# A change to a kernel

A Trainium2 kernel in raw Bass. Each change is traced through the code before it is run; then its result is given, and at the end why.

## The kernel

This version passes the check below. Parts that the changes do not touch are left out, as marked.

~~~python
from contextlib import ExitStack
import numpy as np
import concourse.bass as bass
from concourse import mybir
F32 = mybir.dt.float32
F32R = mybir.dt.float32r
BF16 = mybir.dt.bfloat16
ALU = mybir.AluOpType
ACT = mybir.ActivationFunctionType
AX = mybir.AxisListType
P = 128
NF4 = np.array([-1.0, -0.6961928009986877, -0.5250730514526367, -0.39491748809814453,
                -0.28444138169288635, -0.18477343022823334, -0.09105003625154495, 0.0,
                0.07958029955625534, 0.16093020141124725, 0.24611230194568634,
                0.33791524171829224, 0.44070982933044434, 0.5626170039176941,
                0.7229568362236023, 1.0], dtype=np.float32)
BOUNDS = (NF4[:-1] + NF4[1:]) * np.float32(0.5)
LEVELS = len(BOUNDS)
QBLOCK = 64
EPS = 1e-5
TINY = 1.2e-38
STEEP = float(2.0 ** 64)
def level_bound(i):
    b = BOUNDS[i]
    return float(b if NF4[i + 1] > 0 else np.nextafter(b, np.float32(2.0), dtype=np.float32))
def layer_kernel(nc, x, wq, bq, wk, bk, wv, bv, w1, w2, w3, out):
    B, S, E = x.shape
    T = B * S
    KC = E // P
    H, D = 32, 16
    HID = w1.shape[0]
    NJ = -(-HID // P)
    HLAST = HID - (NJ - 1) * P
    Q4 = 4
    BK, TB = 512, 256
    NBK, NHB = T // BK, T // TB
    TI, GI = TB // Q4, 16
    NG = TI // GI
    GG = NHB * NG
    DV = D + 1
    MV = Q4 * DV
    Q_RUNS = ((0, 3), (0, 2), (0, 1))
    K_RUNS = ((0, 3), (1, 2), (2, 1))
    KS = D * 6
    TS = TB + 16
    GROUPS = [range(0, 4), range(4, 8), range(8, NJ)]
    NJG = 4
    STEPS = [(g, b, j) for g in range(len(GROUPS)) for b in range(NBK) for j in GROUPS[g]]
    NS = len(STEPS)
    BLOCK_OF = [g * NBK + b for g, b, _ in STEPS]
    LAST_STEP = [max(s for s in range(NS) if BLOCK_OF[s] == n) for n in range(3 * NBK)]
    FIRST_STEP = [min(s for s in range(NS) if BLOCK_OF[s] == n) for n in range(3 * NBK)]
    def rows_of(j):
        return HLAST if j == NJ - 1 else P
    UNITS = []
    for g, js in enumerate(GROUPS):
        UNITS += [("w", g, j) for j in js] + [("t", g, t) for t in range(2)]
    NU = len(UNITS)
    NU0 = len(GROUPS[0]) + 2
    def valid(g):
        return min(HID, P * (GROUPS[g][-1] + 1)) - P * GROUPS[g][0]
    def even_width(g):
        return -(-valid(g) // QBLOCK) * QBLOCK
    def odd_width(g):
        return -(-(valid(g) + QBLOCK // 2) // QBLOCK) * QBLOCK
    def width(u):
        kind, g, _ = UNITS[u]
        return 2 * E if kind == "w" else even_width(g) + odd_width(g)
    def parts_of(u):
        kind, _, j = UNITS[u]
        return rows_of(j) if kind == "w" else P
    WMAX = max(width(u) for u in range(NU))
    NBMAX = WMAX // QBLOCK
    NY = 3
    NQK, NV, NPV = 6, 4, 4
    TV = TI + 8
# ... lines 77 to 79 left out
    qk_d = nc.dram_tensor("qk_parts", [2, NHB, 3 * E, TS], BF16, kind="Internal").ap()
    v_d = nc.dram_tensor("v_blocks", [NHB, E, TB], F32, kind="Internal").ap()
    dq_d = nc.dram_tensor("dequantised", [NU, P, WMAX], F32, kind="Internal").ap()
    x1_d = nc.dram_tensor("x1_parts", [NBK, P, 2, KC, BK], F32, kind="Internal").ap()
    LV_P = [1, 1, 1, 1, 1, 1, 1, 1, 1, 2, 2, 2] * NBK
    LV_P[:4] = [0, 1, 1, 1]
    LV_A = [2] * GG
    for b in range(NBK - 1):
        LV_A[8 * b + 10:8 * b + 13] = [1, 1, 1]
    LV_F = [(2, 3)] * (8 * NJG) + [(0, 0)] * (NS - 8 * NJG)
    TURNS = [("w", 0, c) for c in range(KC)] + [("x", 0, c) for c in range(KC)]
# ... lines 91 to 95 left out
    HEADS = [range(0, 7), range(7, 14), range(14, 21), range(21, 28), range(28, 32)]
    CT_AT, XT_AT, MOMENTS_AT, NORM_AT, F_AT = {}, {}, {}, {}, {}
    for b in range(NBK - 1):
        for k in range(len(HEADS)):
            CT_AT.setdefault(8 * b + 10 + k // 2, []).append(("ct", b, k))
        MOMENTS_AT[8 * b + 12] = b
        NORM_AT[8 * b + 13] = b
        for c in range(KC):
            XT_AT.setdefault(8 * b + 14 + c // 2, []).append(("xt", b, c))
    LATE = {8 * b + 8 + k: 8 * b + 13 for b in range(NBK - 1) for k in range(2)}
    CONTEXT_AT = {}
    for G in range(GG):
        CONTEXT_AT.setdefault(max(G + 3, LATE.get(G, 0)), []).append(G)
    for G in range(GG):
        TURNS += CT_AT.get(G, []) + XT_AT.get(G, [])
    T_UNITS = [u for u in range(NU0) if UNITS[u][0] == "t"]
    W_UNITS = [u for u in range(NU0) if UNITS[u][0] == "w"]
# ... lines 113 to 116 left out
    F_TURNS = {0: [("xt", NBK - 1, 0), ("xt", NBK - 1, 1)], 1: [("xt", NBK - 1, 2), ("xt", NBK - 1, 3)]}
    done = 0
    finished = []
    for at, n in enumerate(LV_P + LV_A + [sum(p) for p in LV_F]):
        done += n
        while len(finished) < NU and done >= LEVELS * (len(finished) + 1):
            finished.append(at - len(LV_P) - len(LV_A))
    assert len(finished) == NU and finished[NU0 - 1] < -4
    RELOAD_AT = {}
    at = 2
    for u in range(NU0, NU):
        g = UNITS[u][1]
        at = max(at, finished[u] + 2, NBK * NJG + 2 if g == 2 else 0)
        if len(F_TURNS.get(at, [])) >= 2:
            at += 1
        F_TURNS[at] = [("f", u, s) for s in range(2)]
        RELOAD_AT.setdefault(max(finished[u] + 1, 0 if g == 1 else NBK * NJG + 1), []).append(u)
    for s in range(NS):
        TURNS += F_TURNS.get(s, [])
    TURN = {key: n for n, key in enumerate(TURNS)}
    HIGH = {key: n for n, key in enumerate(k for k in TURNS if k[0] != "ct")}
    with ExitStack() as both, ExitStack() as proj, ExitStack() as att:
        def sb(name, shape, dt, stack=both):
            return stack.enter_context(nc.sbuf_tensor(name, shape, dt))
        def sem(name):
            return both.enter_context(nc.semaphore(name))
        def bank(name, n):
            return both.enter_context(nc.psum_tensor(name, [P, n, 512], F32))
        ident = sb("ident", [P, P], F32)
        bias = sb("bias", [P, 3, KC], F32)
        bound_b = sb("bound_b", [P, LEVELS], F32)
        half_neg = sb("half_neg", [P, Q4], F32)
        st6 = sb("st6", [P, Q4, 6], F32)
        mv = sb("mv", [P, Q4, 2], F32)
        ve = sb("ve", [P, Q4], F32)
        rstd = sb("rstd", [P, Q4], F32)
        nmr = sb("nmr", [P, Q4], F32)
        crec = sb("crec", [P, 2, 7 * Q4], F32)
        smax = sb("smax", [P, 2, GI], F32)
        nf_max = sb("nf_max", [P, 2, NBMAX], F32)
        nf_den = sb("nf_den", [P, NBMAX], F32)
        nf_rec = sb("nf_rec", [P, NBMAX], F32)
        part = sb("part", [P, T // P, E], F32)
        nf_w = sb("nf_w", [P, 2, WMAX], F32)
        nf_acc = sb("nf_acc", [P, WMAX], F32)
        nf_st = sb("nf_st", [P, WMAX], F32)
        nf_y = sb("nf_y", [P, NY, WMAX], F32)
        w_hl = [sb(f"w_hl{i}", [P, 2, KC, E], F32R, proj) for i in range(3)]
        x_hl = [sb(f"x_hl{i}", [P, 2, KC, BK], F32R, proj) for i in range(2)]
        qk_p = sb("qk_p", [P, NQK, 3, BK + TS - TB], BF16, proj)
        qk_r = sb("qk_r", [P, 3, BK], F32, proj)
        v_t = sb("v_t", [P, NV, BK], F32, proj)
        room = sb("room", [P, 2200], F32, proj)
        wst = sb("wst", [P, 2, KC, E], F32, proj)
        proj.close()
        st_0 = [sb(n, [KS, H, TS], BF16, att) for n in ("q_st0", "k_st0")]
        st_1 = [sb(n, [KS, H, TS], BF16, att) for n in ("q_st1", "k_st1")]
        stacks = (st_0, st_1)
        ctx = sb("ctx", [MV, H, P], F32, att)
        prob = sb("prob", [P, 2, GI, H], F32, att)
        probT = sb("probT", [P, 2, GI, H], F32, att)
        y_tmp = sb("y_tmp", [P, 7 * Q4 * D], F32, att)
        x1_st = sb("x1_st", [P, 2, 2, BK], F32R, att)
        v_bd_1 = sb("v_bd_1", [P, MV, TV], F32, att)
        v_bd_0 = sb("v_bd_0", [P, MV, TV], F32, att)
        v_bd = (v_bd_0, v_bd_1)
        att.close()
        f1_la = sb("f1_la", [P, 2, KC, NJG * P], F32R)
        f3_la = sb("f3_la", [P, NJG, E], F32R)
        f3_ha = sb("f3_ha", [P, NJG, E], F32R)
# ... lines 187 to 199 left out
        s_ident = sem("s_ident")
        s_const = sem("s_const")
        s_vzero = sem("s_vzero")
        s_pad = sem("s_pad")
        s_x = [sem(f"s_xin{b}") for b in range(NBK)]
        s_w = [sem(f"s_win{i}") for i in range(3)]
        s_bias = sem("s_bias")
        s_tr = sem("s_tr")
        s_th = sem("s_th")
        s_tl = sem("s_tl")
# ... lines 210 to 231 left out
        s_ve = sem("s_ve")
        s_rstd = sem("s_rstd")
# ... lines 234 to 239 left out
        s_nrec = sem("s_nrec")
        s_nnorm = sem("s_nnorm")
        s_ny = sem("s_ny")
        s_nacc = sem("s_nacc")
        s_dq = sem("s_dq")
        s_dst = sem("s_dst")
# ... lines 246 to 262 left out
        s_out = sem("s_out")
        def wait(eng, s, value):
            if value > 0:
                eng.wait_ge(s, value)
        def of_slot(n, slot, slots):
            return (n - slot + slots - 1) // slots
        def parts_stored(eng, tiles):
            for r in range(NQK):
                wait(eng, s_stq[r], 32 * of_slot(tiles, r, NQK))
        def values_stored(eng, tiles):
            for r in range(NV):
                wait(eng, s_stv[r], 16 * of_slot(tiles, r, NV))
        def x1_stored(eng, b):
            for r in range(2):
                eng.wait_ge(s_stx[r], 16 * 2 * (b + 1))
        def slot_of(i, part):
            return part if i == 0 else 2 - part
        def psum_free(eng, tau):
            b, k = divmod(tau, 3 * KC)
            if k < 2 * KC:
                eng.wait_ge(s_qr, 2 * KC * b + k + 1)
            else:
                eng.wait_ge(s_vev, KC * b + k - 2 * KC + 1)
        def down_over(eng, step):
            n = BLOCK_OF[step]
            if step == LAST_STEP[n]:
                eng.wait_ge(s_sum, Q4 * (n + 1))
            else:
                eng.wait_ge(s_down, step + 1 - n)
        def blocks(t):
            return t.rearrange("p (b k) -> p b k", k=QBLOCK)
        def turn_bank(key):
            return ps_t[:, TURN[key] % 2]
        def turn_shape(key):
            kind, u, s = key
# ... lines 298 to 311 left out
        def cols(b, e=None):
            return slice(Q4 * b, Q4 * b + Q4)
        block = both.enter_context(nc.Block())
        @block.sync
        def _(sp):
            loaded = [0]
            def load_x(b):
                for e in range(2):
                    sp.dma_start(part[TI * e:TI * e + TI, cols(b)],
                                 xf[BK * b + TB * e:BK * b + TB * e + TB, :].rearrange("(q i) f -> i q f", q=Q4)
                                 ).then_inc(s_x[b], 16)
            def load_unit():
                u = loaded[0]
                if u == NU:
                    return
                loaded[0] += 1
                kind, g, k = UNITS[u]
                wait(sp, s_ny, LEVELS * (u - 1))
                if kind == "w":
                    for w in range(2):
                        sp.dma_start(nf_w[0:parts_of(u), u % 2, E * w:E * w + E],
                                     (w1, w2)[w][P * k:P * k + parts_of(u), :]).then_inc(s_nld[u % 2], 16)
                else:
                    rows = w3_pairs[P * k:P * k + P]
                    first, n, odd = P * GROUPS[g][0], even_width(g), odd_width(g)
                    sp.dma_start(nf_w[:, u % 2, 0:n], rows[:, first:first + n]).then_inc(s_nld[u % 2], 16)
                    first += HID - QBLOCK // 2
                    sp.dma_start(nf_w[:, u % 2, n:n + odd], rows[:, first:first + odd]).then_inc(s_nld[u % 2], 16)
            def levels(n, state=[0]):
                state[0] += n
                while loaded[0] < NU and state[0] >= LEVELS * (loaded[0] - 1):
                    load_unit()
            def store_unit(u):
                sp.wait_ge(s_dq, u + 1)
                sp.dma_start(dq_d[u, 0:parts_of(u), 0:width(u)], nf_st[0:parts_of(u), 0:width(u)]).then_inc(s_dst, 16)
            stored = [0]
            def store_units(slot):
                while stored[0] < NU and finished[stored[0]] < slot:
                    store_unit(stored[0])
                    stored[0] += 1
            def reload(u):
                kind, g, k = UNITS[u]
                sp.wait_ge(s_dst, 16 * (u + 1))
                if kind == "w":
                    at = P * (k - GROUPS[g][0])
                    for w in range(2):
                        sp.dma_start(f1[g % 2][1][0:parts_of(u), w, :, at:at + P].bitcast(F32),
                                     dq_d[u, 0:parts_of(u), E * w:E * w + E].rearrange("p (c k) -> p c k", c=KC)
                                     ).then_inc(s_rld[u], 16)
                else:
                    for r, first in enumerate((0, even_width(g) + QBLOCK // 2)):
                        home = f3[g % 2][1][:, :, TB * k + P * r:TB * k + P * r + P].bitcast(F32)
                        whole = valid(g) // P
                        sp.dma_start(home[:, 0:whole], dq_d[u, :, first:first + P * whole].rearrange(
                            "p (j h) -> p j h", h=P)).then_inc(s_rld[u], 16)
                        if valid(g) % P:
                            sp.dma_start(home[:, whole, 0:valid(g) % P],
                                         dq_d[u, :, first + P * whole:first + valid(g)]).then_inc(s_rld[u], 16)
            def load_stack(i, hb):
                stack, runs, s_ld = stacks[hb % 2][i], (Q_RUNS, K_RUNS)[i], (s_ldq, s_ldk)[i][hb % 2]
                row = 0
                for first, n in runs:
                    sp.dma_start(stack[row:row + D * n].rearrange("r h t -> r (h t)"),
                                 qk_d[i, hb, first * E:(first + n) * E].rearrange("(r h) t -> r (h t)", h=H)
                                 ).then_inc(s_ld, 16)
                    row += D * n
            def load_v(hb):
                for q in range(Q4):
                    sp.dma_start(v_bd[hb % 2][32 * q:32 * q + 32, DV * q:DV * q + D, 0:TI],
                                 v_d[hb].rearrange("(d t) s -> t d s", d=D)[:, :, TI * q:TI * q + TI]
                                 ).then_inc(s_ldv[hb % 2], 16)
# ... lines 383 to 391 left out
            sp.wait_ge(s_pad, 1)
            for tau in range(3 * KC * NBK + 1):
                b, k = divmod(tau - 1, 3 * KC)
                if tau and k < 2 * KC:
                    i, m = divmod(k, KC)
                    n = 2 * KC * b + k
                    sp.wait_ge(s_ql, n + 1)
                    for e in range(2):
                        sp.dma_start(qk_d[i, 2 * b + e].rearrange("(a f) t -> f a t", a=3)[P * m:P * m + P],
                                     qk_p[:, n % NQK, :, TB * e:TB * e + TS]).then_inc(s_stq[n % NQK], 16)
                elif tau:
                    m = k - 2 * KC
                    n = KC * b + m
                    sp.wait_ge(s_vev, n + 1)
                    sp.dma_start(v_d[2 * b:2 * b + 2, P * m:P * m + P].rearrange("e f t -> f e t"),
                                 v_t[:, n % NV].rearrange("p (e t) -> p e t", e=2)).then_inc(s_stv[n % NV], 16)
                store_units(tau - len(LV_P) - len(LV_A))
                if tau < len(LV_P):
                    levels(LV_P[tau])
# ... lines 411 to 415 left out
            values_stored(sp, KC)
            sp.wait_ge(s_vzero, 1 + Q4)
            load_v(0)
            load_stack(0, 1)
            load_stack(1, 1)
            for G in range(GG):
# ... lines 422 to 424 left out
                if g == 1 and hb + 1 < NHB:
                    if hb:
                        sp.wait_ge(s_pv, NG * hb)
                    else:
                        sp.wait_ge(s_vzero, 2 + 2 * Q4)
                    values_stored(sp, KC * ((hb + 1) // 2 + 1))
                    load_v(hb + 1)
                if g == 3 and hb + 2 < NHB:
# ... lines 433 to 435 left out
                    load_stack(1, hb + 2)
                if G == GG - NG:
                    sp.wait_ge(s_score, GG - NG)
                    for u in T_UNITS + W_UNITS:
                        reload(u)
                for key in XT_AT.get(G, []):
                    _, b, c = key
                    sp.wait_ge(s_tl, TURN[key] + 1)
                    sp.dma_start(x1_d[b, :, :, c], x1_st[:, c % 2].bitcast(F32)).then_inc(s_stx[c % 2], 16)
            def load_x1(n):
                if n == 0:
                    sp.wait_ge(s_score, GG)
                elif n == 1:
                    sp.wait_ge(s_tr, TURN[("ct", NBK - 1, len(HEADS) - 1)] + 1)
                else:
                    sp.wait_ge(s_up, LAST_STEP[n - 2] + 1)
                x1_stored(sp, n % NBK)
                sp.dma_start(x1_hl[n % 2][:].bitcast(F32), x1_d[n % NBK]).then_inc(s_ldx[n % 2], 16)
            def store_out(b, q):
                sp.wait_ge(s_o, Q4 * b + q + 1)
                for e in range(2):
                    t0 = BK * b + TB * e + TI * q
                    sp.dma_start(of[t0:t0 + TI, :], part[TI * e:TI * e + TI, Q4 * b + q]).then_inc(s_out, 16)
            load_x1(0)
            load_x1(1)
            for s in range(NS):
                g, b, j = STEPS[s]
                store_units(s)
                levels(sum(LV_F[s]))
                if s == 0:
                    sp.wait_ge(s_pv, GG)
                if s == NBK * NJG + 1:
                    sp.wait_ge(s_sum, Q4 * NBK)
                for u in RELOAD_AT.get(s, []):
                    reload(u)
                for key in F_TURNS.get(s, []):
                    if key[0] == "xt":
                        _, bb, c = key
                        sp.wait_ge(s_tl, TURN[key] + 1)
                        sp.dma_start(x1_d[bb, :, :, c], x1_st[:, c % 2].bitcast(F32)).then_inc(s_stx[c % 2], 16)
                n = BLOCK_OF[s]
                if s == LAST_STEP[n] and n + 2 < 3 * NBK:
                    load_x1(n + 2)
                if g == 2 and b and s == FIRST_STEP[n] + 1:
                    for q in range(Q4):
                        store_out(b - 1, q)
            for q in range(Q4):
                store_out(NBK - 1, q)
            sp.wait_ge(s_out, 16 * 2 * Q4 * NBK)
        @block.gpsimd
        def _(pool):
            pool.memset(qk_p[:, :, :, BK:], 0.0).then_inc(s_pad, 1)
            pool.memset(ident[:], 0.0).then_inc(s_ident, 1)
            pool.wait_ge(s_ident, 1)
            pool.affine_select(out=ident[:], in_=ident[:], compare_op=ALU.not_equal, fill=1.0, base=0,
                               pattern=[[-1, P]], channel_multiplier=1).then_inc(s_ident, 1)
            for i in range(LEVELS):
                pool.memset(bound_b[:, i:i + 1], -level_bound(i) * STEEP).then_inc(s_const, 1)
            pool.memset(half_neg[:], -0.5).then_inc(s_const, 1)
            pool.wait_ge(s_tr, TURN[("w", 2, KC - 1)] + 1)
            for slot in range(2):
                if slot:
                    pool.wait_ge(s_vzero, 1 + Q4)
                    pool.wait_ge(s_ql, 2 * KC * NBK)
                    parts_stored(pool, 2 * KC * NBK)
                    values_stored(pool, KC * NBK)
                pool.memset(v_bd[slot][:], 0.0).then_inc(s_vzero, 1)
                pool.wait_ge(s_vzero, (1 + Q4) * slot + 1)
                for q in range(Q4):
                    pool.memset(v_bd[slot][32 * q:32 * q + 32, DV * q + D], 1.0).then_inc(s_vzero, 1)
            for b in range(NBK):
                pool.wait_ge(s_ve, b + 1)
                pool.wait_ge(s_const, LEVELS + 1)
                pool.tensor_tensor(rstd[:], ve[:], half_neg[:], ALU.pow).then_inc(s_rstd, 1)
            for n in range(Q4 * NBK):
                q = n % Q4
                pool.wait_ge(s_ve2, n + 1)
                wait(pool, s_o, n - Q4 + 1)
                pool.tensor_tensor(rstd[:, q:q + 1], ve[:, q:q + 1], half_neg[:, 0:1], ALU.pow).then_inc(s_rstd2, 1)
        @block.scalar
        def _(act):
            level = [0]
            def steep(n):
                for at in range(level[0], min(level[0] + n, LEVELS * NU)):
                    u, i = divmod(at, LEVELS)
                    p, w = parts_of(u), width(u)
                    if i == 0:
                        act.wait_ge(s_nnorm, u + 1)
                    wait(act, s_nacc, at - NY + 1)
                    act.activation(nf_y[0:p, at % NY, 0:w], nf_w[0:p, u % 2, 0:w], ACT.Identity,
                                   bias=bound_b[0:p, i:i + 1], scale=STEEP).then_inc(s_ny, 1)
                level[0] = min(level[0] + n, LEVELS * NU)
            def high(key):
                act.wait_ge(s_tr, TURN[key] + 1)
                kind, k, c = key
                if kind == "w":
                    dst, src = w_hl[k][:, 0, c], turn_bank(key)
                elif kind == "x":
# ... lines 534 to 536 left out
                elif kind == "xt":
                    wait(act, s_stx[c % 2], 16 * (2 * k + c // 2))
                    dst, src = x1_st[:, c % 2, 0], turn_bank(key)
                else:
# ... lines 541 to 543 left out
                    if g == 0:
                        act.wait_ge(s_score, GG)
                    elif g == 1:
                        x1_stored(act, NBK - 1)
# ... lines 548 to 550 left out
            def part_high(n):
                b, k = divmod(n, 2 * KC)
                i, m = divmod(k, KC)
                tau = 3 * KC * b + k
                act.wait_ge(s_proj, tau + 1)
                wait(act, s_stq[n % NQK], 32 * (n // NQK))
                act.activation(qk_p[:, n % NQK, slot_of(i, 0), 0:BK], ps_p[:, tau % 3], ACT.Identity,
                               bias=bias[:, i, m:m + 1]).then_inc(s_qh, 1)
            def part_middle(n):
                i = n % (2 * KC) // KC
                act.wait_ge(s_qr, n + 1)
                act.activation(qk_p[:, n % NQK, slot_of(i, 1), 0:BK], qk_r[:, n % 3], ACT.Copy).then_inc(s_qm, 1)
            def value(n):
                b, m = divmod(n, KC)
                tau = 3 * KC * b + 2 * KC + m
                act.wait_ge(s_proj, tau + 1)
                wait(act, s_stv[n % NV], 16 * (n // NV))
                act.activation(v_t[:, n % NV], ps_p[:, tau % 3], ACT.Identity, bias=bias[:, 2, m:m + 1]
                               ).then_inc(s_vev, 1)
            def exp(G):
                act.wait_ge(s_ssub, G + 1)
                act.activation(prob[:, G % 2], prob[:, G % 2], ACT.Exp, scale=1.0 / float(np.sqrt(np.float32(D)))
                               ).then_inc(s_exp, 1)
            def context(G):
                hb, g = divmod(G, NG)
                b, e = divmod(hb, 2)
                act.wait_ge(s_pv, G + 1)
                if e == 0 and g == 0 and b:
                    act.wait_ge(s_tr, TURN[("ct", b - 1, len(HEADS) - 1)] + 1)
                at = TI * e + GI * g
                act.activation(ctx[:, :, at:at + GI],
                               ps_p[0:MV, (G + 3) % NPV].rearrange("p (i h) -> p h i", h=H), ACT.Copy
                               ).then_inc(s_ctx, 1)
            def norm_1(b):
                act.wait_ge(s_nmr, b + 1)
                for q in range(Q4):
                    t = part[:, Q4 * b + q]
                    act.activation(t, t, ACT.Identity, bias=nmr[:, q:q + 1], scale=rstd[:, q:q + 1]
                                   ).then_inc(s_x1, 1)
            def norm_2(b, q):
                act.wait_ge(s_nmr2, Q4 * b + q + 1)
                t = part[:, Q4 * b + q]
                act.activation(t, t, ACT.Identity, bias=nmr[:, q:q + 1], scale=rstd[:, q:q + 1]).then_inc(s_o, 1)
            def load_w(i):
                w = (wq, wk, wv)[i].rearrange("(h m q) e -> q h m e", m=KC, q=Q4)
                for q in range(Q4):
                    act.dma_start(wst[32 * q:32 * q + 32, i % 2], w[q]).then_inc(s_w[i], 16)
# ... lines 598 to 602 left out
            for c in range(KC):
                high(("x", 0, c))
            act.wait_ge(s_const, LEVELS + 1)
            act.wait_ge(s_bias, 16 * 3 * Q4)
            for tau in range(3 * KC * NBK):
# ... lines 608 to 643 left out
            for s in range(NS):
# ... lines 645 to 647 left out
                if s == 0:
                    act.wait_ge(s_y, len(HEADS) * NBK)
                wait(act, s_hl, s - 1)
                act.activation(silu[0:rows, s % 2], ps_s[0:rows, 0], ACT.Silu).then_inc(s_silu, 1)
                steep(LV_F[s][0])
# ... lines 653 to 665 left out
        def _(pe):
            def three(dst, wh, wl, rh, rl, start, stop):
                pe.matmul(dst, wh, rh, start=start, stop=False)
                pe.matmul(dst, wh, rl, start=False, stop=False)
                return pe.matmul(dst, wl, rh, start=False, stop=stop)
            def turn(key):
                n = TURN[key]
                wait(pe, s_tl, n - 1)
                kind, k, c = key
                dst = turn_bank(key)
# ... lines 676 to 692 left out
                else:
                    u, s = k, c
                    kind, g, k = UNITS[u]
                    pe.wait_ge(s_rld[u], 64 if kind == "t" and valid(g) % P else 32)
                    if kind == "w":
                        rows, jj = rows_of(k), k - GROUPS[g][0]
# ... lines 699 to 701 left out
                    else:
                        for a, j in enumerate(GROUPS[g][2 * s:2 * s + 2]):
                            src = f3[g % 2][1][:, 2 * s + a, TB * k:TB * k + TB].bitcast(F32)
                            for r in range(2):
                                t = pe.transpose(dst[0:rows_of(j), TB * a + P * r:TB * a + P * r + P],
                                                 src[:, P * r:P * r + rows_of(j)], ident[:])
                t.then_inc(s_tr, 1)
            def project(tau):
                b, k = divmod(tau, 3 * KC)
                i, m = divmod(k, KC)
                if tau >= 3:
                    psum_free(pe, tau - 3)
                if k == 0:
                    pe.wait_ge(s_th, HIGH[("x", b, KC - 1)] + 1)
                    pe.wait_ge(s_tl, TURN[("x", b, KC - 1)] + 1)
                if b == 0 and m == 0:
                    pe.wait_ge(s_th, HIGH[("w", i, KC - 1)] + 1)
                    pe.wait_ge(s_tl, TURN[("w", i, KC - 1)] + 1)
                w, xx = w_hl[i], x_hl[b % 2]
                for c in range(KC):
# ... lines 722 to 724 left out
            def scores(G):
                hb, g = divmod(G, NG)
                if g == 0:
                    pe.wait_ge(s_ldq[hb % 2], 16 * 3 * (hb // 2 + 1))
                    pe.wait_ge(s_ldk[hb % 2], 16 * 3 * (hb // 2 + 1))
                wait(pe, s_ssub, G - 1)
                q_st, k_st = stacks[hb % 2]
                for i in range(GI):
# ... lines 733 to 737 left out
            def values(G):
                hb, g = divmod(G, NG)
                if G == 0:
                    pe.wait_ge(s_vev, KC * NBK)
                if g == 0:
                    pe.wait_ge(s_ldv[hb % 2], 16 * Q4 * (hb // 2 + 1))
                pe.wait_ge(s_probT, G + 1)
                wait(pe, s_ctx, G - NPV + 1)
                for i in range(GI):
                    t = pe.matmul(ps_p[0:MV, (G + 3) % NPV, i * H:(i + 1) * H], v_bd[hb % 2][:, :, g * GI + i],
                                  probT[:, G % 2, i], start=True, stop=True)
                t.then_inc(s_pv, 1)
            def gate_up(s):
# ... lines 751 to 754 left out
                if b == 0:
                    last = ("f", UNITS.index(("w", g, j)), 1)
                    pe.wait_ge(s_th, HIGH[last] + 1)
                    pe.wait_ge(s_tl, TURN[last] + 1)
                xx = x1_hl[n % 2]
                for w, s_done in enumerate((s_gate, s_up)):
                    if s == 0:
                        pe.wait_ge(s_ssub, GG)
                    wait(pe, (s_silu, s_hid)[w], s)
                    fh, fl = (t[:, w, :, jj * P:jj * P + rows] for t in f1[g % 2])
                    for c in range(KC):
# ... lines 766 to 768 left out
            def down(s):
# ... lines 770 to 772 left out
                pe.wait_ge(s_hl, s + 1)
                if b == 0 and s == FIRST_STEP[n]:
                    last = ("f", UNITS.index(("t", g, 1)), 1)
                    pe.wait_ge(s_th, HIGH[last] + 1)
                    pe.wait_ge(s_tl, TURN[last] + 1)
                if s == 0:
                    pe.wait_ge(s_ctx, GG)
                fh, fl = (t[0:rows, jj] for t in f3[g % 2])
                for q in range(Q4):
                    if s == FIRST_STEP[n]:
                        wait(pe, s_drain, Q4 * (n - 1) + q + 1)
                    hh, hl = (hid_hl[0:rows, s % 2, a, q * P:(q + 1) * P] for a in range(2))
                    t = three(ps_p[:, q], hh, hl, fh, fl, s == FIRST_STEP[n], s == LAST_STEP[n])
# ... lines 786 to 792 left out
            for c in range(KC):
                turn(("x", 0, c))
            for tau in range(3 * KC * NBK):
                b, k = divmod(tau, 3 * KC)
                i, m = divmod(k, KC)
                if b == 0 and i < 2:
                    turn(("w", i + 1, m))
                elif b + 1 < NBK and i == 2:
                    turn(("x", b + 1, m))
                project(tau)
            for G in range(GG):
                scores(G)
                for key in CT_AT.get(G, []):
# ... lines 806 to 808 left out
                for key in XT_AT.get(G, []):
                    turn(key)
            values(GG - 2)
            for key in TAIL_1:
                turn(key)
            values(GG - 1)
            for key in TAIL_2:
                turn(key)
            for k in range(len(HEADS)):
                turn(("ct", NBK - 1, k))
            for key in TAIL_3:
                turn(key)
            for s in range(NS):
                gate_up(s)
                for key in F_TURNS.get(s, []):
                    turn(key)
                if s:
                    down(s - 1)
            down(NS - 1)
        @block.vector
        def _(dve):
            level = [0]
            def biggest(u):
                p, w = parts_of(u), width(u)
                dve.wait_ge(s_nld[u % 2], 32 * (u // 2 + 1))
                dve.tensor_reduce(nf_max[0:p, u % 2, 0:w // QBLOCK], blocks(nf_w[0:p, u % 2, 0:w]), AX.X, ALU.max,
                                  apply_absolute_value=True).then_inc(s_nmax, 1)
            def denominator(u):
                p, nb = parts_of(u), width(u) // QBLOCK
                dve.wait_ge(s_nmax, u + 1)
                dve.tensor_scalar(nf_den[0:p, 0:nb], nf_max[0:p, u % 2, 0:nb], TINY, None, ALU.max
                                  ).then_inc(s_nden, 1)
            def reciprocal(u):
                p, nb = parts_of(u), width(u) // QBLOCK
                dve.wait_ge(s_nden, u + 1)
                dve.reciprocal(nf_rec[0:p, 0:nb], nf_den[0:p, 0:nb]).then_inc(s_nrec, 1)
            def normalise(u):
                p, w = parts_of(u), width(u)
                dve.wait_ge(s_nrec, u + 1)
                v = blocks(nf_w[0:p, u % 2, 0:w])
                dve.tensor_tensor(v, v, nf_rec[0:p, 0:w // QBLOCK].unsqueeze(2).to_broadcast(
                    [p, w // QBLOCK, QBLOCK]), ALU.mult).then_inc(s_nnorm, 1)
            def scale(u):
                p, w = parts_of(u), width(u)
                dve.wait_ge(s_nacc, LEVELS * (u + 1))
                wait(dve, s_dst, 16 * u)
                dve.tensor_tensor(blocks(nf_st[0:p, 0:w]), blocks(nf_acc[0:p, 0:w]),
                                  nf_max[0:p, u % 2, 0:w // QBLOCK].unsqueeze(2).to_broadcast(
                                      [p, w // QBLOCK, QBLOCK]), ALU.mult).then_inc(s_dq, 1)
            BEFORE = {9: biggest, 10: denominator, 11: reciprocal, 12: normalise}
            def lift(n):
                for at in range(level[0], min(level[0] + n, LEVELS * NU)):
                    u, i = divmod(at, LEVELS)
                    p, w = parts_of(u), width(u)
                    acc, y = nf_acc[0:p, 0:w], nf_y[0:p, at % NY, 0:w]
                    dve.wait_ge(s_ny, at + 1)
                    if i == 0:
                        wait(dve, s_dq, u)
                        dve.tensor_scalar(acc, y, float(NF4[1]), float(NF4[0]), ALU.min, ALU.max
                                          ).then_inc(s_nacc, 1)
                    else:
                        dve.wait_ge(s_nacc, at)
                        dve.scalar_tensor_tensor(out=acc, in0=y, scalar=float(NF4[i + 1]), in1=acc,
                                                 op0=ALU.min, op1=ALU.max).then_inc(s_nacc, 1)
                    if i in BEFORE and u + 1 < NU:
                        BEFORE[i](u + 1)
                    if i == LEVELS - 1:
                        scale(u)
                level[0] = min(level[0] + n, LEVELS * NU)
            def low(key):
                dve.wait_ge(s_th, HIGH[key] + 1)
                kind, k, c = key
                src = turn_bank(key)
                if kind == "w":
                    hi, lo = w_hl[k][:, 0, c], w_hl[k][:, 1, c]
                elif kind == "x":
                    hi, lo = x_hl[k % 2][:, 0, c], x_hl[k % 2][:, 1, c]
                elif kind == "xt":
                    hi, lo = x1_st[:, c % 2, 0], x1_st[:, c % 2, 1]
                else:
                    src, (hi, lo) = turn_shape(key)
                dve.tensor_tensor(lo, src, hi.bitcast(F32), ALU.subtract).then_inc(s_tl, 1)
            def part_rest(n):
                b, k = divmod(n, 2 * KC)
                i, m = divmod(k, KC)
                dve.wait_ge(s_qh, n + 1)
                dve.scalar_tensor_tensor(out=qk_r[:, n % 3], in0=ps_p[:, (3 * KC * b + k) % 3],
                                         scalar=bias[:, i, m:m + 1], in1=qk_p[:, n % NQK, slot_of(i, 0), 0:BK],
                                         op0=ALU.add, op1=ALU.subtract).then_inc(s_qr, 1)
            def part_low(n):
                i = n % (2 * KC) // KC
                dve.wait_ge(s_qm, n + 1)
                dve.tensor_tensor(qk_p[:, n % NQK, slot_of(i, 2), 0:BK], qk_r[:, n % 3], qk_p[:, n % NQK, slot_of(i, 1), 0:BK],
                                  ALU.subtract).then_inc(s_ql, 1)
            def scores_of(G):
                return ps_s[:, G % 2].rearrange("p (i t) -> p i t", t=H)
            def highest(G):
                dve.wait_ge(s_score, G + 1)
                dve.tensor_reduce(smax[:, G % 2], scores_of(G), AX.X, ALU.max).then_inc(s_smax, 1)
            def shift(G):
                dve.wait_ge(s_smax, G + 1)
                dve.tensor_tensor(prob[:, G % 2], scores_of(G), smax[:, G % 2].unsqueeze(2).to_broadcast([P, GI, H]),
                                  ALU.subtract).then_inc(s_ssub, 1)
            def swap(G):
                dve.wait_ge(s_exp, G + 1)
                wait(dve, s_pv, G - 1)
                dve.transpose(probT[:, G % 2].rearrange("p i h -> p (i h)"),
                              prob[:, G % 2].rearrange("p i h -> p (i h)")).then_inc(s_probT, 1)
            def add_context(key):
                _, b, k = key
                hs = HEADS[k]
                n, h = len(HEADS) * b + k, len(hs)
                dve.wait_ge(s_tr, TURN[key] + 1)
                src = turn_bank(key)[:, 0:h * MV].rearrange("p (h q d) -> p h q d", q=Q4, d=DV)
                rec = crec[:, k % 2, 0:h * Q4].rearrange("p (h q) -> p h q", q=Q4)
                dve.reciprocal(rec, src[:, :, :, D]).then_inc(s_crec, 1)
                dve.wait_ge(s_crec, n + 1)
                tmp = y_tmp[:, 0:h * Q4 * D].rearrange("p (h q d) -> p h q d", q=Q4, d=D)
                dve.tensor_tensor(tmp, src[:, :, :, 0:D], rec.unsqueeze(3).to_broadcast([P, h, Q4, D]), ALU.mult
                                  ).then_inc(s_tl, 1)
                dve.wait_ge(s_tl, TURN[key] + 1)
                y = part[:, cols(b), D * hs[0]:D * (hs[-1] + 1)].rearrange("p q (h d) -> p h q d", d=D)
                dve.tensor_tensor(y, y, tmp, ALU.add).then_inc(s_y, 1)
            def moments(b):
                dve.wait_ge(s_y, len(HEADS) * (b + 1))
                for q in range(Q4):
                    dve.bn_stats(st6[:, q], part[:, Q4 * b + q]).then_inc(s_bn, 1)
                for q in range(Q4):
                    dve.wait_ge(s_bn, Q4 * b + q + 1)
                    dve.bn_aggr(mv[:, q], st6[:, q]).then_inc(s_mv, 1)
                dve.wait_ge(s_mv, Q4 * (b + 1))
                dve.tensor_scalar(ve[:], mv[:, :, 1], EPS, None, ALU.add).then_inc(s_ve, 1)
            def mean_shift(b):
                dve.wait_ge(s_rstd, b + 1)
                dve.scalar_tensor_tensor(out=nmr[:], in0=mv[:, :, 0], scalar=-1.0, in1=rstd[:],
                                         op0=ALU.mult, op1=ALU.mult).then_inc(s_nmr, 1)
            for c in range(KC):
                low(("w", 0, c))
            for c in range(KC):
                low(("x", 0, c))
            for step in (biggest, denominator, reciprocal, normalise):
                step(0)
            dve.wait_ge(s_bias, 16 * 3 * Q4)
            for tau in range(3 * KC * NBK):
                b, k = divmod(tau, 3 * KC)
                i, m = divmod(k, KC)
                if b == 0 and i < 2:
                    low(("w", i + 1, m))
                elif b + 1 < NBK and i == 2:
                    low(("x", b + 1, m))
                if i < 2:
                    n = 2 * KC * b + k
                    part_rest(n)
                    if k:
                        part_low(n - 1)
                elif m == 0:
                    part_low(2 * KC * b + 2 * KC - 1)
                lift(LV_P[tau])
            for G in range(GG):
                highest(G)
                if G:
                    swap(G - 1)
                else:
                    parts_stored(dve, 2 * KC * NBK)
                    values_stored(dve, KC * NBK)
                shift(G)
                if G in NORM_AT:
                    mean_shift(NORM_AT[G])
                lift(LV_A[G] // 2)
                for key in CT_AT.get(G, []):
                    add_context(key)
                if G in MOMENTS_AT:
                    moments(MOMENTS_AT[G])
                for key in XT_AT.get(G, []):
                    low(key)
                lift(LV_A[G] - LV_A[G] // 2)
            swap(GG - 1)
            for key in TAIL_1 + TAIL_2:
                low(key)
# ... lines 988 to 995 left out
            def drain(n):
                b = n % NBK
                for q in range(Q4):
# ... lines 999 to 1001 left out
                    if n >= 2 * NBK:
# ... lines 1003 to 1007 left out
                        dve.wait_ge(s_mv2, a)
                        dve.tensor_scalar(ve[:, q:q + 1], mv[:, q, 1:2], EPS, None, ALU.add).then_inc(s_ve2, 1)
                if n >= 2 * NBK:
                    for q in range(Q4):
# ... lines 1012 to 1016 left out
            for s in range(NS):
# ... lines 1018 to 1023 left out
                h = silu[0:rows, s % 2]
                dve.tensor_tensor(h, h, ps_s[0:rows, 1], ALU.mult).then_inc(s_hid, 1)
                lift(LV_F[s][0])
                dve.wait_ge(s_hh, s + 1)
# ... lines 1028 to 1033 left out
_INS = ["L0_attn_hidden_states", "L0_attn_wq", "L0_attn_bq", "L0_attn_wk", "L0_attn_bk", "L0_attn_wv",
        "L0_attn_bv", "L0_ffn_w1", "L0_ffn_w2", "L0_ffn_w3"]
def kernel(**inputs):
# ... lines 1037 to 1040 left out
    for name in _INS:
        a = np.ascontiguousarray(inputs[name])
        arrays[f"in_{name}"] = a
        args.append(nc.dram_tensor(f"in_{name}", a.shape, mybir.dt.from_np(a.dtype), kind="ExternalInput").ap())
    shape = inputs["L0_attn_hidden_states"].shape
    args.append(nc.dram_tensor("out_0", shape, F32, kind="ExternalOutput").ap())
# ... lines 1047 to 1050 left out
~~~

## The check

Each version is built for the chip and then run in the instruction-level simulator with its race detector on. The run must end, and the outputs must be finite and agree with the reference within bounds. A version can fail by a data race, a semaphore race, a deadlock, NaN or inf, wrong values, a read of memory that it has not written, or a refusal by the build. The simulator fills memory that was never written with NaN and refuses most reads of bytes that still belong to an earlier tile.

## Change 1, to the kernel above

~~~diff
--- before.py
+++ after.py
@@ -158,8 +158,7 @@
         nf_rec = sb("nf_rec", [P, NBMAX], F32)
         part = sb("part", [P, T // P, E], F32)
         nf_w = sb("nf_w", [P, 2, WMAX], F32)
-        nf_acc = sb("nf_acc", [P, WMAX], F32)
-        nf_st = sb("nf_st", [P, WMAX], F32)
+        nf_acc = sb("nf_acc", [P, 2, WMAX], F32)
         nf_y = sb("nf_y", [P, NY, WMAX], F32)
         w_hl = [sb(f"w_hl{i}", [P, 2, KC, E], F32R, proj) for i in range(3)]
         x_hl = [sb(f"x_hl{i}", [P, 2, KC, BK], F32R, proj) for i in range(2)]
@@ -343,7 +342,7 @@
                     load_unit()
             def store_unit(u):
                 sp.wait_ge(s_dq, u + 1)
-                sp.dma_start(dq_d[u, 0:parts_of(u), 0:width(u)], nf_st[0:parts_of(u), 0:width(u)]).then_inc(s_dst, 16)
+                sp.dma_start(dq_d[u, 0:parts_of(u), 0:width(u)], nf_acc[0:parts_of(u), u % 2, 0:width(u)]).then_inc(s_dst, 16)
             stored = [0]
             def store_units(slot):
                 while stored[0] < NU and finished[stored[0]] < slot:
@@ -492,8 +491,30 @@
             for i in range(LEVELS):
                 pool.memset(bound_b[:, i:i + 1], -level_bound(i) * STEEP).then_inc(s_const, 1)
             pool.memset(half_neg[:], -0.5).then_inc(s_const, 1)
-            pool.wait_ge(s_tr, TURN[("w", 2, KC - 1)] + 1)
-            for slot in range(2):
+            pool.wait_ge(s_const, LEVELS + 1)
+            level = [0]
+            def normalise(u):
+                p, w = parts_of(u), width(u)
+                pool.wait_ge(s_nrec, u + 1)
+                v = blocks(nf_w[0:p, u % 2, 0:w])
+                pool.tensor_tensor(v, v, nf_rec[0:p, 0:w // QBLOCK].unsqueeze(2).to_broadcast(
+                    [p, w // QBLOCK, QBLOCK]), ALU.mult).then_inc(s_nnorm, 1)
+            def scale(u):
+                p, w = parts_of(u), width(u)
+                pool.wait_ge(s_nacc, LEVELS * (u + 1))
+                acc = blocks(nf_acc[0:p, u % 2, 0:w])
+                pool.tensor_tensor(acc, acc,
+                                   nf_max[0:p, u % 2, 0:w // QBLOCK].unsqueeze(2).to_broadcast(
+                                       [p, w // QBLOCK, QBLOCK]), ALU.mult).then_inc(s_dq, 1)
+            def around(n):
+                for at in range(level[0], min(level[0] + n, LEVELS * NU)):
+                    u, i = divmod(at, LEVELS)
+                    if i == 8 and u + 1 < NU:
+                        normalise(u + 1)
+                    if i == LEVELS - 1:
+                        scale(u)
+                level[0] = min(level[0] + n, LEVELS * NU)
+            def clear(slot):
                 if slot:
                     pool.wait_ge(s_vzero, 1 + Q4)
                     pool.wait_ge(s_ql, 2 * KC * NBK)
@@ -503,10 +524,25 @@
                 pool.wait_ge(s_vzero, (1 + Q4) * slot + 1)
                 for q in range(Q4):
                     pool.memset(v_bd[slot][32 * q:32 * q + 32, DV * q + D], 1.0).then_inc(s_vzero, 1)
-            for b in range(NBK):
-                pool.wait_ge(s_ve, b + 1)
-                pool.wait_ge(s_const, LEVELS + 1)
-                pool.tensor_tensor(rstd[:], ve[:], half_neg[:], ALU.pow).then_inc(s_rstd, 1)
+                pool.wait_ge(s_vzero, (1 + Q4) * (slot + 1))
+            normalise(0)
+            for tau in range(3 * KC * NBK):
+                if tau == 3 * KC:
+                    pool.wait_ge(s_tr, TURN[("w", 2, KC - 1)] + 1)
+                    clear(0)
+                around(LV_P[tau])
+            clear(1)
+            for G in range(GG):
+                around(LV_A[G] // 2)
+                if G in MOMENTS_AT:
+                    b = MOMENTS_AT[G]
+                    pool.wait_ge(s_ve, b + 1)
+                    pool.tensor_tensor(rstd[:], ve[:], half_neg[:], ALU.pow).then_inc(s_rstd, 1)
+                around(LV_A[G] - LV_A[G] // 2)
+            pool.wait_ge(s_ve, NBK)
+            pool.tensor_tensor(rstd[:], ve[:], half_neg[:], ALU.pow).then_inc(s_rstd, 1)
+            for s in range(NS):
+                around(sum(LV_F[s]))
             for n in range(Q4 * NBK):
                 q = n % Q4
                 pool.wait_ge(s_ve2, n + 1)
@@ -831,6 +867,7 @@
             def biggest(u):
                 p, w = parts_of(u), width(u)
                 dve.wait_ge(s_nld[u % 2], 32 * (u // 2 + 1))
+                wait(dve, s_dq, u - 1)
                 dve.tensor_reduce(nf_max[0:p, u % 2, 0:w // QBLOCK], blocks(nf_w[0:p, u % 2, 0:w]), AX.X, ALU.max,
                                   apply_absolute_value=True).then_inc(s_nmax, 1)
             def denominator(u):
@@ -842,28 +879,15 @@
                 p, nb = parts_of(u), width(u) // QBLOCK
                 dve.wait_ge(s_nden, u + 1)
                 dve.reciprocal(nf_rec[0:p, 0:nb], nf_den[0:p, 0:nb]).then_inc(s_nrec, 1)
-            def normalise(u):
-                p, w = parts_of(u), width(u)
-                dve.wait_ge(s_nrec, u + 1)
-                v = blocks(nf_w[0:p, u % 2, 0:w])
-                dve.tensor_tensor(v, v, nf_rec[0:p, 0:w // QBLOCK].unsqueeze(2).to_broadcast(
-                    [p, w // QBLOCK, QBLOCK]), ALU.mult).then_inc(s_nnorm, 1)
-            def scale(u):
-                p, w = parts_of(u), width(u)
-                dve.wait_ge(s_nacc, LEVELS * (u + 1))
-                wait(dve, s_dst, 16 * u)
-                dve.tensor_tensor(blocks(nf_st[0:p, 0:w]), blocks(nf_acc[0:p, 0:w]),
-                                  nf_max[0:p, u % 2, 0:w // QBLOCK].unsqueeze(2).to_broadcast(
-                                      [p, w // QBLOCK, QBLOCK]), ALU.mult).then_inc(s_dq, 1)
-            BEFORE = {9: biggest, 10: denominator, 11: reciprocal, 12: normalise}
+            BEFORE = {6: biggest, 7: denominator, 8: reciprocal}
             def lift(n):
                 for at in range(level[0], min(level[0] + n, LEVELS * NU)):
                     u, i = divmod(at, LEVELS)
                     p, w = parts_of(u), width(u)
-                    acc, y = nf_acc[0:p, 0:w], nf_y[0:p, at % NY, 0:w]
+                    acc, y = nf_acc[0:p, u % 2, 0:w], nf_y[0:p, at % NY, 0:w]
                     dve.wait_ge(s_ny, at + 1)
                     if i == 0:
-                        wait(dve, s_dq, u)
+                        wait(dve, s_dst, 16 * (u - 1))
                         dve.tensor_scalar(acc, y, float(NF4[1]), float(NF4[0]), ALU.min, ALU.max
                                           ).then_inc(s_nacc, 1)
                     else:
@@ -872,8 +896,6 @@
                                                  op0=ALU.min, op1=ALU.max).then_inc(s_nacc, 1)
                     if i in BEFORE and u + 1 < NU:
                         BEFORE[i](u + 1)
-                    if i == LEVELS - 1:
-                        scale(u)
                 level[0] = min(level[0] + n, LEVELS * NU)
             def low(key):
                 dve.wait_ge(s_th, HIGH[key] + 1)
@@ -946,7 +968,7 @@
                 low(("w", 0, c))
             for c in range(KC):
                 low(("x", 0, c))
-            for step in (biggest, denominator, reciprocal, normalise):
+            for step in (biggest, denominator, reciprocal):
                 step(0)
             dve.wait_ge(s_bias, 16 * 3 * Q4)
             for tau in range(3 * KC * NBK):
~~~

### Trace

1. The diff, hunk by hunk.
   - `nf_st` is removed and `nf_acc` becomes `[P, 2, WMAX]`.
   - `store_unit` reads `nf_acc[..., u % 2, ...]` and still increments `s_dst`.
   - Pool gains a wait on `s_const`, plus `normalise`, `scale`, `around` and `clear`. These touch `nf_w`, `nf_rec`, `nf_max`, `nf_acc`, `s_nrec`, `s_nnorm`, `s_nacc` and `s_dq`.
   - Pool's order changes: `clear(0)` at tau 12, `clear(1)` after the tau loop, and the `rstd` powers inside the G loop, with the last one after it.
   - `biggest` gains `wait(dve, s_dq, u - 1)`.
   - DVE loses `normalise` and `scale`, and with `scale` goes `wait(dve, s_dst, 16 * u)`. `BEFORE` moves to levels 6, 7, 8.
   - `lift` uses slot `u % 2`; at level 0 the wait on `s_dq >= u` becomes `s_dst >= 16 * (u - 1)`.
   - The DVE prologue no longer calls `normalise(0)`.

2. Space and legality. `nf_acc` plus `nf_st` took 2·WMAX fp32 values per partition, and the new `nf_acc` takes the same. The Pool operands are fp32 in SBUF, none in PSUM, and the op is a plain `mult`; the Trainium skill (GPSIMD Engine Reference) bars that engine from PSUM. Each name has one writer before its first read: `nf_rec` by `reciprocal`, `nf_max` by `biggest`.

3. Sizes. H·D = 512 makes E 512 and KC 4. `LEVELS` is 15. The sum of the first 12 entries of `LV_P` is 14, and each later block adds 15. Hence unit 0 finishes at tau 12 (level 14) and unit 1 at tau 24 (level 29), and level 30, the first of unit 2, falls in tau 25. These need NBK of at least 3; the shape itself is not printed, and the fit of `LV_F` (8·NJG steps covering two groups) points to NBK = 4.

4. Can DVE overwrite `nf_rec` while Pool still reads it? `reciprocal(u+1)` runs after DVE waited `s_ny` for level 8 of unit u. ACT issued that unit only after `s_nnorm >= u + 1`, so `normalise(u)` had completed. Ordered.

5. Can `biggest(u)` overwrite the `nf_max` slot that `scale(u - 2)` reads? `s_dq >= u - 1` means scales 0..u-2 are done. For u = 2 that is `s_dq >= 1`, scale 0. The new line closes it.

6. `nf_w`: `load_unit(u)` waits `s_ny >= 15(u - 1)`, so ACT has finished unit u-2, which itself followed `normalise(u - 2)`. `biggest` at level 6 needs unit u+1 loaded. SP issues that load in the trip where the count reaches 15u, which is never later than the trip holding level 15u + 6. No loop arises there.

7. Does Pool's new order deadlock?
   - At tau 12 `clear(0)` waits for the turn `("w", 2, 3)`, which PE issues at tau 7; levels 0 to 13 need nothing from `clear(0)`.
   - `clear(1)` waits for all projections and stores. SP's tau loop only waits for `s_dq` of units whose slot is past, and Pool has done those scales already.
   - At G = 8b + 12 Pool waits `s_ve`; DVE issues `moments(b)` before the second half of its lift in the same G. `mean_shift(b)` at 8b + 13 then finds `s_rstd`.
   - The last `s_ve` wait depends on left-out tail lines, and no level work separates it from the F loop.

   Each wait is met by work that precedes it.

8. `s_vzero`: `clear(0)` leaves it at 5, with a wait for 5 added at its end; `clear(1)` takes it to 6 and then 10. SP waits for 5 and for 2 + 8 = 10. The counts match.

9. The removed wait. Previously `scale(u)` did `wait(dve, s_dst, 16 * u)` before raising `s_dq` to u + 1, and `store_unit(u)` does `sp.wait_ge(s_dq, u + 1)`. So store u could not be issued until stores 0..u-1 had fully landed, and at most one store was ever counting on `s_dst`. Is that still so? The new `scale` on Pool waits only `s_nacc >= 15(u + 1)`. Behind that stands DVE's level-0 wait of unit u, `s_dst >= 16(u - 1)`, which covers stores 0..u-2. Store u-1 is not covered. So neither of these two waits keeps stores u-1 and u from being in flight together on the one semaphore.

10. By hand for the first nontrivial wait, unit 2 level 0: `s_dst >= 16`, meant for store 0.
    - Store 0 is issued after `s_dq >= 1`, at SP's tau 13.
    - Store 1 is issued after `s_dq >= 2`, which `scale(1)` raises once `s_nacc >= 30`, at SP's tau 25.
    - Level 0 of unit 1 waited for `16 * 0`, which `wait` skips.
    - Between the two stores SP waits `s_ql`, `s_vev`, `s_ny` and `s_dq`, but not `s_dst`.
    - DVE reaches level 30 in tau 25, after `part_low(16)`, which raises `s_ql` to 17 and lets SP proceed to store 1.

    So store 1's increments are neither after DVE's wait nor after store 0's increments.

11. Does sharing the SP queue order them? The Trainium skill (DMA: Bandwidth & Descriptors) states that completion is not FIFO per issuing engine, and that with two DMAs in flight on one semaphore a wait for 16·(k+1) can pass before DMA k has landed, since DMA k+1's engine completions fill the count. This wait has that form: it asks for 16 on a semaphore that both stores raise. The neighbouring semaphores `s_nld`, `s_stq`, `s_stx` and `s_ldx` are split by slot; `s_dst` is a single semaphore.

12. A middle case, SP's `reload(5)` at G = 28 (under NBK = 4): it waits `s_dst >= 96`. Unit 5 finishes at G = 16 and unit 6 at G = 25, so stores 0..6 have been issued. Level 0 of unit 6 waited only for 80. Stores 5 and 6 are again issued with no wait for 96 between them.

13. Consequence for bytes: that wait is the one placed to guard `nf_acc` slot 0 at unit 2 against store 0's read. In practice store 0 has some twelve projection trips to finish, so the values are likely right. The semaphore condition itself holds on every schedule, if no edge orders the two increments.

14. Other places. `rstd` is rewritten for b+1 only after `s_ve`, whose producer lies past `mean_shift(b)`. `s_dq`, `s_nnorm` and `s_nacc` each have one engine incrementing by 1. Nothing else is open in the printed lines.

15. Weighing. Data dependencies, counts, space and progress close. The likely break is the lost chain that kept one store in flight on `s_dst`; if no other edge orders the two stores, DVE's wait can from unit 2 on be met by increments of two different DMAs. A data race on `nf_acc` would follow from the same gap but is secondary. The forecast is a semaphore race, first at the wait for 16 on `s_dst`.

Verdict before the run: it fails with a semaphore race (chance of passing: 17 in 100).

### Result

The version passed the check. It also gave the right result on a Trainium2 chip.

## Why change 1 passed

A near version failed with a data race:

~~~text
RaceCondition: Serialization hazard (Pool instruction with Q7 core 0 writing SBUF partitions 32-47 then Pool instruction with Q7 core 2 writing SBUF partitions 32-47): the earlier instruction is Pool instruction #29 and engine Pool is only synchronized with Pool instructions through #27 when the current instruction issues; two Q7 cores both reading, or both writing, the same 16 SBUF partitions at the same time can corrupt data and hang the Pool engine (seen on trn2 hardware). Make the Pool engine wait for the earlier instruction's completion before it issues the current one.
Earlier instruction:
[cut]
~~~

From that version to this one:

~~~diff
--- before.py
+++ after.py
@@ -525,4 +525,5 @@
                 for q in range(Q4):
                     pool.memset(v_bd[slot][32 * q:32 * q + 32, DV * q + D], 1.0).then_inc(s_vzero, 1)
+                pool.wait_ge(s_vzero, (1 + Q4) * (slot + 1))
             normalise(0)
             for tau in range(3 * KC * NBK):
@@ -867,4 +868,5 @@
                 p, w = parts_of(u), width(u)
                 dve.wait_ge(s_nld[u % 2], 32 * (u // 2 + 1))
+                wait(dve, s_dq, u - 1)
                 dve.tensor_reduce(nf_max[0:p, u % 2, 0:w // QBLOCK], blocks(nf_w[0:p, u % 2, 0:w]), AX.X, ALU.max,
                                   apply_absolute_value=True).then_inc(s_nmax, 1)
~~~

The riskiest place is Pool's new order: `clear(slot)` is now followed directly by Pool work over all partitions. The memset of `v_bd[slot][32 * q:32 * q + 32, DV * q + D]` starts at partition 32 for q = 1, so core 0 serves partitions 32-47. An operand starting at partition 0, as in `scale`, gives those partitions to core 2.

After `clear(0)` at tau 12, `around` reaches level 14 and `scale(0)`. Its wait on `s_nacc` orders Pool behind DVE, not behind Pool's own memsets. The line that orders them is `pool.wait_ge(s_vzero, (1 + Q4) * (slot + 1))`: it needs 5, then 10, so all the ones memsets have completed.

The near version lacks that line; the other line it lacks, `wait(dve, s_dq, u - 1)`, holds DVE back for `nf_max` (step 5) and plays no part in this pair. Its message reports core 0 writing partitions 32-47, then core 2 writing the same ones, with Pool synchronized only through #27 while the earlier instruction is #29. The pair is the q = 1 memset of `clear(0)` and `scale(0)`: among Pool's printed lines only that memset's operand starts at partition 32, and `scale(0)` is the next Pool instruction after it that starts at partition 0. The rule comes from the message; the Trainium skill (GPSIMD Engine Reference) agrees that consecutive Pool instructions are no barrier between cores.

In the kernel before the change, `rstd` came next on Pool only after both slots' memsets; between the slots stood `pool.wait_ge(s_vzero, 1 + Q4)`. The `s_ve` wait of `rstd` stood behind SP's `s_vzero` wait for `2 + 2 * Q4`.

The trace in hindsight. Step 8 went wrong by omission. It counted "a wait for 5 added at its end" and never asked which Pool instruction follows the memsets or how the cores are counted from start partition 32; step 2 asked only whether the operands are legal. The printed order of `clear(0)` then `around(LV_P[tau])` shows the pair.

Steps 9 to 11 found no wait on `s_dst` that puts store 1's increments after store 0's completion. Step 13 went too far in saying the semaphore condition "holds on every schedule", and step 15 in building on it: neither followed ACT's waits on `s_stq` for stores that SP issues after store 0. Both stores are issued on SP, about twelve projection trips apart. No message settles why the checker reported nothing. The passing version still has no wait on `s_dst` between the two stores. Overlapping stores, which the skill's DMA page warns about, were not run as a separate case, and one good chip run does not exclude them.

To carry over. Two same-queue DMAs sharing a semaphore are a risk on the chip when the later one's increments are ordered neither after the wait nor after the increments that the wait counts; sharing it is not by itself grounds for a confident forecast of a reported semaphore race.
